# Attention head output: folding the four partial sums by a PE transpose and a VectorE reduce instead of a selector matmul

A Trainium2 kernel in raw Bass, reviewed for correctness before it was run.

## The reference

~~~python
import numpy as np
import jax
import jax.numpy as jnp
def _softmax(x, axis=-1):
    return jax.nn.softmax(x, axis=axis)
def _gelu(x):
    return jax.nn.gelu(x, approximate=True)
def _silu(x):
    return jax.nn.silu(x)
def _sigmoid(x):
    return jax.nn.sigmoid(x)
def _layernorm(x, axis=-1, eps=1e-05):
    m = jnp.mean(x, axis=axis, keepdims=True)
    v = jnp.var(x, axis=axis, keepdims=True)
    return (x - m) / jnp.sqrt(v + eps)
def _scatter_add(tgt, idx, src, axis=0):
    return tgt.at[idx].add(src)
def _segment_sum(src, seg, n):
    return jax.ops.segment_sum(src, seg, n)
kernel_name = 'mk_macaron_d1_jaxref_r4_947964'
def setup_inputs(seed: int=0):
    np.random.seed(seed)
    _w = jnp.asarray
    def _L0_attn_setup():
        import jax, jax.numpy as jnp
        import numpy as np
        B, S, E, H = (2, 512, 256, 16)
        HD = E // H
        def _rope_tables(seq_len, head_dim, dtype=jnp.float32):
            i = jnp.arange(head_dim // 2, dtype=dtype)
            angles = jnp.power(jnp.asarray(10000.0, dtype), 2.0 * i / head_dim)
            theta = jnp.arange(seq_len, dtype=dtype)[:, None] * angles[None, :]
            cos = jnp.cos(theta)[None, :, None, :]
            sin = jnp.sin(theta)[None, :, None, :]
            return (cos, sin)
        def _apply_rope(t, cos, sin):
            tr, ti = (t[..., 0::2], t[..., 1::2])
            out_r = tr * cos - ti * sin
            out_i = tr * sin + ti * cos
            return jnp.stack([out_r, out_i], axis=-1).reshape(t.shape)
        key = jax.random.key(seed)
        ks = jax.random.split(key, 5)
        x = jax.random.normal(ks[0], (B, S, E), dtype=jnp.float32)
        w_q = jax.random.normal(ks[1], (H * HD, E), dtype=jnp.float32) * 0.02
        w_k = jax.random.normal(ks[2], (H * HD, E), dtype=jnp.float32) * 0.02
        w_v = jax.random.normal(ks[3], (H * HD, E), dtype=jnp.float32) * 0.02
        w_o = jax.random.normal(ks[4], (E, H * HD), dtype=jnp.float32) * 0.02
        return {'x': x, 'w_q': w_q, 'w_k': w_k, 'w_v': w_v, 'w_o': w_o}
    _L0_attn_in = _L0_attn_setup()
    def _L0_ffn_setup():
        import jax, jax.numpy as jnp
        import numpy as np
        BLOCK = 16
        _GRID = jnp.array([0.0, 0.5, 1.0, 1.5, 2.0, 3.0, 4.0, 6.0], dtype=jnp.float32)
        _MID = jnp.array([0.25, 0.75, 1.25, 1.75, 2.5, 3.5, 5.0], dtype=jnp.float32)
        def fp4_quant_dequant(x):
            shape = x.shape
            xb = x.reshape(shape[:-1] + (shape[-1] // BLOCK, BLOCK))
            scale = jnp.max(jnp.abs(xb), axis=-1, keepdims=True) / 6.0
            scale = jnp.maximum(scale, jnp.float32(1e-12))
            xn = xb / scale
            idx = jnp.searchsorted(_MID, jnp.abs(xn))
            q = _GRID[idx] * jnp.sign(xn) * scale
            return q.reshape(shape)
        def fp4_linear(x, w):
            xq = fp4_quant_dequant(x)
            wq = fp4_quant_dequant(w)
            return jnp.einsum('bsk,nk->bsn', xq, wq)
        key = jax.random.key(seed)
        k1, k2, k3, k4 = jax.random.split(key, 4)
        H, I = (256, 704)
        x = jax.random.normal(k1, (4, 1024, H), dtype=jnp.float32)
        w_gate = jax.random.normal(k2, (I, H), dtype=jnp.float32) * 0.02
        w_up = jax.random.normal(k3, (I, H), dtype=jnp.float32) * 0.02
        w_down = jax.random.normal(k4, (H, I), dtype=jnp.float32) * 0.02
        return {'x': x, 'w_gate': w_gate, 'w_up': w_up, 'w_down': w_down}
    _L0_ffn_in = _L0_ffn_setup()
    _d = {'L0_attn_x': _L0_attn_in['x'], 'L0_attn_w_q': _L0_attn_in['w_q'], 'L0_attn_w_k': _L0_attn_in['w_k'], 'L0_attn_w_v': _L0_attn_in['w_v'], 'L0_attn_w_o': _L0_attn_in['w_o'], 'L0_ffn_w_gate': _L0_ffn_in['w_gate'], 'L0_ffn_w_up': _L0_ffn_in['w_up'], 'L0_ffn_w_down': _L0_ffn_in['w_down']}
    _x0 = _d['L0_attn_x']
    _d['L0_attn_x'] = jax.random.normal(jax.random.fold_in(jax.random.key(seed), 1), (1, 4096, 256), dtype=_x0.dtype)
    del _x0
    return _d
def reference(L0_attn_x, L0_attn_w_q, L0_attn_w_k, L0_attn_w_v, L0_attn_w_o, L0_ffn_w_gate, L0_ffn_w_up, L0_ffn_w_down):
    def _L0_attn_ref(x, w_q, w_k, w_v, w_o):
        import jax, jax.numpy as jnp
        import numpy as np
        B, S, E, H = (2, 512, 256, 16)
        HD = E // H
        def _rope_tables(seq_len, head_dim, dtype=jnp.float32):
            i = jnp.arange(head_dim // 2, dtype=dtype)
            angles = jnp.power(jnp.asarray(10000.0, dtype), 2.0 * i / head_dim)
            theta = jnp.arange(seq_len, dtype=dtype)[:, None] * angles[None, :]
            cos = jnp.cos(theta)[None, :, None, :]
            sin = jnp.sin(theta)[None, :, None, :]
            return (cos, sin)
        def _apply_rope(t, cos, sin):
            tr, ti = (t[..., 0::2], t[..., 1::2])
            out_r = tr * cos - ti * sin
            out_i = tr * sin + ti * cos
            return jnp.stack([out_r, out_i], axis=-1).reshape(t.shape)
        b, s, _ = x.shape
        q = (x @ w_q.T).reshape(b, s, H, HD)
        k = (x @ w_k.T).reshape(b, s, H, HD)
        v = (x @ w_v.T).reshape(b, s, H, HD)
        cos, sin = _rope_tables(s, HD, x.dtype)
        q = _apply_rope(q, cos, sin)
        k = _apply_rope(k, cos, sin)
        att = jnp.einsum('bqhd,bkhd->bhqk', q, k) / jnp.sqrt(jnp.asarray(HD, x.dtype))
        att = jax.nn.softmax(att, axis=-1)
        y = jnp.einsum('bhqk,bkhd->bqhd', att, v).reshape(b, s, H * HD)
        return y @ w_o.T
    def _L0_ffn_ref(x, w_gate, w_up, w_down):
        import jax, jax.numpy as jnp
        import numpy as np
        BLOCK = 16
        _GRID = jnp.array([0.0, 0.5, 1.0, 1.5, 2.0, 3.0, 4.0, 6.0], dtype=jnp.float32)
        _MID = jnp.array([0.25, 0.75, 1.25, 1.75, 2.5, 3.5, 5.0], dtype=jnp.float32)
        def fp4_quant_dequant(x):
            shape = x.shape
            xb = x.reshape(shape[:-1] + (shape[-1] // BLOCK, BLOCK))
            scale = jnp.max(jnp.abs(xb), axis=-1, keepdims=True) / 6.0
            scale = jnp.maximum(scale, jnp.float32(1e-12))
            xn = xb / scale
            idx = jnp.searchsorted(_MID, jnp.abs(xn))
            q = _GRID[idx] * jnp.sign(xn) * scale
            return q.reshape(shape)
        def fp4_linear(x, w):
            xq = fp4_quant_dequant(x)
            wq = fp4_quant_dequant(w)
            return jnp.einsum('bsk,nk->bsn', xq, wq)
        gate = fp4_linear(x, w_gate)
        y = fp4_linear(x, w_up)
        h = jax.nn.silu(gate) * y
        return fp4_linear(h, w_down)
    x = L0_attn_x
    x = x + 0.5 * _L0_ffn_ref(_layernorm(x, axis=-1), L0_ffn_w_gate, L0_ffn_w_up, L0_ffn_w_down)
    x = x + _L0_attn_ref(_layernorm(x, axis=-1), L0_attn_w_q, L0_attn_w_k, L0_attn_w_v, L0_attn_w_o)
    x = x + 0.5 * _L0_ffn_ref(_layernorm(x, axis=-1), L0_ffn_w_gate, L0_ffn_w_up, L0_ffn_w_down)
    return x
_drawn_inputs = setup_inputs
def setup_inputs(seed=0):
    import zlib
    import numpy as np
    out = dict(_drawn_inputs(seed))
    spreads = {}
    factors = {'L0_attn_w_q': 8.0, 'L0_attn_w_k': 8.0, 'L0_attn_w_v': 8.0, 'L0_attn_w_o': 8.0}
    for name, (base, spread) in spreads.items():
        noise = np.random.default_rng([zlib.crc32(name.encode()), seed]).standard_normal(out[name].shape)
        drawn = base * np.exp(spread * noise) if base else spread * noise
        out[name] = jnp.asarray(drawn.astype(out[name].dtype))
    for name, factor in factors.items():
        out[name] = (out[name] * factor).astype(out[name].dtype)
    return out
~~~

## The kernel before

This version passed the check below.

Parts that the change does not touch are left out, as marked.

~~~python
from contextlib import ExitStack
import concourse.bass as bass
from concourse import mybir
F32 = mybir.dt.float32
BF16 = mybir.dt.bfloat16
U32 = mybir.dt.uint32
ALU = mybir.AluOpType
ACT = mybir.ActivationFunctionType
AX = mybir.AxisListType
P = 128
TOK = 4096
E = 256
KE = E // P
NT = TOK // P
HEADS = 16
HD = E // HEADS
INNER = 704
BLOCK = 16
XB = E // BLOCK
HB = INNER // BLOCK
HALF = INNER // 2
WG = 88
NG = INNER // WG
KI = 6
LAST = INNER - 5 * P
EPS = 1e-5
NP = 3
Q_RUNS = [(0, 0, 3), (3, 0, 2), (5, 0, 1)]
K_RUNS = [(0, 0, 1), (1, 0, 1), (2, 0, 1), (3, 1, 1), (4, 1, 1), (5, 2, 1)]
ROWS = HD * 6
SHIFT = 2
QB = 512
NQB = TOK // QB
QT = QB // P
KT = TOK // P
UNITS = HEADS * NQB
VW = 32
EXPONENT = 0x7F800000
MAGIC = 1.5 * 2.0 ** 22
NUDGE = 1.0 - 2.0 ** -22
def wait(engine, sem, value):
    if not isinstance(value, int) or value > 0:
        engine.wait_ge(sem, value)
def blocks(ap):
    return ap.rearrange("p (b k) -> p b k", k=BLOCK)
class Quant:
    STEPS = 7
    def __init__(self, src, n, amax, scale, inv, t, e, codes, step, done, base):
        self.src, self.n, self.amax, self.scale, self.inv = src, n, amax, scale, inv
        self.t, self.e, self.codes, self.step, self.done, self.base = t, e, codes, step, done, base
    def spread(self, ap):
        return ap.unsqueeze(2).to_broadcast([ap.shape[0], self.n, BLOCK])
def quantise(v, *quants):
    for k in range(Quant.STEPS + 1):
        for q in quants:
# ... lines 56 to 61 left out
            elif k == 2:
                ins = v.reciprocal(q.inv, q.scale)
            elif k == 3:
                ins = v.scalar_tensor_tensor(blocks(q.t), blocks(q.src), NUDGE, q.spread(q.inv),
                                             ALU.mult, ALU.mult)
            elif k == 4:
# ... lines 68 to 70 left out
            elif k == 6:
                ins = v.tensor_tensor(q.t, q.t, q.e, ALU.add)
            else:
                ins = v.tensor_tensor(q.codes, q.t, q.e, ALU.subtract)
# ... lines 75 to 77 left out
def memory(nc, ctx):
    m = Layout()
    def sb(name, shape, dt=F32):
        return ctx.enter_context(nc.sbuf_tensor(name, shape, dt))
    m.x = sb("x", [P, NT, E])
    m.ident = sb("ident", [P, P])
    m.w_gu = sb("w_gu", [P, KE, 2 * INNER])
    m.w_dn = sb("w_dn", [P, KI, E])
    m.v = sb("v", [P, KT, HEADS, HD])
    m.y = sb("y", [P, UNITS, QT, HD])
    m.stats = sb("stats", [P, NT, 6])
    m.mean = sb("mean", [P, NT, 2])
    m.rstd = sb("rstd", [P, NT])
    return m
def prepare(nc, m, w_gate, w_up, w_down, x_in, ident_in):
    with ExitStack() as ctx:
        def sb(name, shape, dt=F32):
            return ctx.enter_context(nc.sbuf_tensor(name, shape, dt))
# ... lines 96 to 99 left out
        amax = sb("wp_amax", [P, nb])
        inv = sb("wp_inv", [P, nb])
        scale = [sb(f"wp_scale{i}", [P, nb]) for i in range(3)]
        t = sb("wp_t", [P, NG * E])
        e = sb("wp_e", [P, NG * E])
        r = sb("wp_r", [P, NG * E])
        ps = ctx.enter_context(nc.psum_tensor("wp_ps", [P, 4, 4 * P], F32))
        s_load = [ctx.enter_context(nc.semaphore(f"wp_load{i}")) for i in range(4)]
        s_x = ctx.enter_context(nc.semaphore("wp_x"))
        s_step = ctx.enter_context(nc.semaphore("wp_step"))
        s_code = ctx.enter_context(nc.semaphore("wp_code"))
        s_quant = ctx.enter_context(nc.semaphore("wp_quant"))
        s_turn = ctx.enter_context(nc.semaphore("wp_turn"))
        s_copy = ctx.enter_context(nc.semaphore("wp_copy"))
# ... lines 114 to 128 left out
        def _(sp):
            sp.dma_start(wg[:], w_gate.rearrange("(g p) k -> p g k", p=WG)).then_inc(s_load[0], 16)
            sp.dma_start(wu[:], w_up.rearrange("(g p) k -> p g k", p=WG)).then_inc(s_load[1], 16)
            sp.dma_start(wd[:], w_down.rearrange("(g p) k -> p g k", p=P)).then_inc(s_load[2], 16)
            sp.dma_start(m.ident[:], ident_in).then_inc(s_load[3], 16)
            sp.dma_start(m.x[:], x_in.rearrange("(t p) k -> p t k", p=P)).then_inc(s_x, 16)
        @block.vector
        def _(v):
            for i, (w, rows, n) in enumerate(mats):
# ... lines 138 to 140 left out
                quantise(v, Quant(w[:].rearrange("p g k -> p (g k)"), n, amax[0:rows, 0:n],
                                  scale[i][0:rows, 0:n], inv[0:rows, 0:n], t[0:rows, 0:n * BLOCK],
                                  e[0:rows, 0:n * BLOCK], r[0:rows, 0:n * BLOCK], s_step, s_code,
                                  Quant.STEPS * i))
# ... lines 145 to 155 left out
        def _(pe):
            pe.wait_ge(s_load[3], 16)
            for n, (i, src, rows, cols, _) in enumerate(turns):
                pe.wait_ge(s_quant, i + 1)
                if n >= 4:
                    pe.wait_ge(s_copy, n - 3)
                pe.transpose(ps[0:cols, n % 4, 0:rows], src, m.ident[0:rows, 0:rows]).then_inc(s_turn, 1)
        @block.scalar
        def _(a):
# ... lines 165 to 167 left out
def layernorm_stats(nc, m, name):
    with ExitStack() as ctx:
        root = ctx.enter_context(nc.sbuf_tensor(name + "_root", [P, NT], F32))
        s_step = ctx.enter_context(nc.semaphore(name + "_step"))
        s_var = ctx.enter_context(nc.semaphore(name + "_var"))
        s_root = ctx.enter_context(nc.semaphore(name + "_root"))
        block = ctx.enter_context(nc.Block())
        @block.vector
        def _(v):
            for t in range(NT):
                v.bn_aggr(m.mean[:, t, :], m.stats[:, t, :]).then_inc(s_step, 1)
            v.wait_ge(s_step, NT)
            v.tensor_scalar(root[:], m.mean[:, :, 1], EPS, None, ALU.add).then_inc(s_var, 1)
            v.wait_ge(s_root, 1)
            v.reciprocal(m.rstd[:], root[:]).then_inc(s_step, 1)
        @block.scalar
        def _(a):
            a.wait_ge(s_var, 1)
            a.activation(root[:], root[:], ACT.Sqrt).then_inc(s_root, 1)
def ffn(nc, m, name, out=None):
    with ExitStack() as ctx:
        def sb(n, shape, dt=F32):
            return ctx.enter_context(nc.sbuf_tensor(f"{name}_{n}", shape, dt))
        def sem(n):
            return ctx.enter_context(nc.semaphore(f"{name}_{n}"))
# ... lines 193 to 203 left out
        ps_x = ctx.enter_context(nc.psum_tensor(name + "_ps_x", [P, 512], F32))
        ps_gu = ctx.enter_context(nc.psum_tensor(name + "_ps_gu", [P, 4, 512], F32))
        ps_h = ctx.enter_context(nc.psum_tensor(name + "_ps_h", [P, 2, 512], F32))
        ps_d = ctx.enter_context(nc.psum_tensor(name + "_ps_d", [P, 512], F32))
        s_x_step, s_h_step, s_xn = sem("x_step"), sem("h_step"), sem("xn")
        s_x_codes, s_x_quant, s_x_turn, s_x_copy = (sem("x_" + n) for n in ("codes", "quant", "turn", "copy"))
        s_gate, s_up, s_silu, s_h = sem("gate"), sem("up"), sem("silu"), sem("h")
        s_h_codes, s_h_quant, s_h_turn, s_h_copy = (sem("h_" + n) for n in ("codes", "quant", "turn", "copy"))
        s_down, s_added, s_out = sem("down"), sem("added"), sem("out")
        block = ctx.enter_context(nc.Block())
        gate = ps_gu[:, 0:2, 0:HALF]
        up = ps_gu[:, 2:4, 0:HALF]
        @block.vector
        def _(v):
# ... lines 218 to 230 left out
            def h_codes(i):
                v.wait_ge(s_h, i + 1)
                wait(v, s_h_quant, i)
                return Quant(h[:], HB, h_amax[:], h_scale[:], h_inv[:], h_t[:], h_e[:], h_r[:],
                             s_h_step, s_h_codes, Quant.STEPS * i)
            def add(i):
                v.wait_ge(s_down, i + 1)
                v.scalar_tensor_tensor(m.x[:, i, :], ps_d[:, 0:E], 0.5, m.x[:, i, :],
                                       ALU.mult, ALU.add).then_inc(s_added, 1)
                if out is None:
                    v.wait_ge(s_added, i + 1)
# ... lines 242 to 252 left out
            with v.Fori(2, NT - 3) as i:
                hidden(i)
                quantise(v, h_codes(i), x_codes(i + 2))
                add(i - 2)
                normalise(i + 3)
            for i in range(NT - 3, NT):
# ... lines 259 to 261 left out
                else:
                    quantise(v, h_codes(i))
                add(i - 2)
            add(NT - 2)
            add(NT - 1)
        @block.gpsimd
        def _(g):
# ... lines 269 to 289 left out
        def _(pe):
            def turn_x(i):
                pe.wait_ge(s_x_quant, i + 1)
                wait(pe, s_x_copy, i)
                for k in range(KE):
                    mm = pe.transpose(ps_x[:, k * P:(k + 1) * P], x_q[:, k * P:(k + 1) * P], m.ident[:])
                mm.then_inc(s_x_turn, 1)
            def product(c):
                for k in range(KE):
                    mm = pe.matmul(ps_gu[:, c, 0:HALF], x_turned[:, k, :],
                                   m.w_gu[:, k, c * HALF:(c + 1) * HALF], start=(k == 0), stop=(k == KE - 1))
                return mm
            def gate_product(i):
                pe.wait_ge(s_x_copy, i + 1)
# ... lines 304 to 310 left out
            def turn_h(i):
                pe.wait_ge(s_h_quant, i + 1)
                wait(pe, s_h_copy, i)
                for c in range(KI):
                    n = P if c < KI - 1 else LAST
                    mm = pe.transpose(ps_h[0:n, c // 4, (c % 4) * P:(c % 4 + 1) * P],
                                      h_q[:, c * P:c * P + n], m.ident[:])
                mm.then_inc(s_h_turn, 1)
            def down(i):
                pe.wait_ge(s_h_copy, i + 1)
                wait(pe, s_added, i)
                for c in range(KI):
                    n = P if c < KI - 1 else LAST
                    mm = pe.matmul(ps_d[:, 0:E], h_turned[0:n, c, :], m.w_dn[0:n, c, :],
                                   start=(c == 0), stop=(c == KI - 1))
                mm.then_inc(s_down, 1)
            turn_x(0)
            for i in range(2):
# ... lines 329 to 379 left out
def project(nc, m, wqkv, cos_in, sin_in, q_parts, k_parts):
    with ExitStack() as ctx:
        def sb(n, shape, dt=F32):
            return ctx.enter_context(nc.sbuf_tensor("pj_" + n, shape, dt))
        def sem(n):
            return ctx.enter_context(nc.semaphore("pj_" + n))
        G = E // P
        J = 2 * G
        w = sb("w", [P, KE, 3 * E])
        xn = sb("xn", [P, QT, E])
        x_turned = sb("x_turned", [P, QT, KE, P])
        cos, sin = sb("cos", [P, NT, HD]), sb("sin", [P, NT, HD])
        straight, crossed, rot = (sb(n, [P, 2, 2 * E]) for n in ("straight", "crossed", "rot"))
        rest = sb("rest", [P, J, QB])
        parts = sb("parts", [P, J, NP, QB], BF16)
        ps_x = ctx.enter_context(nc.psum_tensor("pj_ps_x", [P, 512], F32))
        ps_v = ctx.enter_context(nc.psum_tensor("pj_ps_v", [P, 512], F32))
        ps_qk = ctx.enter_context(nc.psum_tensor("pj_ps_qk", [P, 2, 2 * E], F32))
        ps_job = ctx.enter_context(nc.psum_tensor("pj_ps_job", [P, J, QB], F32))
        s_load, s_norm, s_turn, s_copy, s_qkv, s_vcopy = (
            sem(n) for n in ("load", "norm", "turn", "copy", "qkv", "vcopy"))
        s_prod, s_rot, s_rturn, s_p0, s_rest, s_p1, s_p2 = (
            sem(n) for n in ("prod", "rot", "rturn", "p0", "rest", "p1", "p2"))
        s_put = [sem(f"put{j}") for j in range(J)]
        block = ctx.enter_context(nc.Block())
        def heads(ap):
            return ap.rearrange("p (h d) -> p h d", d=HD)
        def pairs(ap, which):
            return ap.rearrange("p (h i two) -> p h i two", two=2, i=HD // 2)[:, :, :, which]
        @block.sync
        def _(sp):
            sp.dma_start(w[:], wqkv.rearrange("(k p) n -> p k n", p=P)).then_inc(s_load, 16)
            sp.dma_start(cos[:], cos_in).then_inc(s_load, 16)
            sp.dma_start(sin[:], sin_in).then_inc(s_load, 16)
            with sp.Fori(0, NQB) as c:
                for j in range(J):
                    sp.wait_ge(s_p2, J * c + j + 1)
                    dst = (q_parts, k_parts)[j // G]
                    sp.dma_start(dst[c, j % G], parts[:, j, :, :]).then_inc(s_put[j], 16)
            for j in range(J):
                sp.wait_ge(s_put[j], 16 * NQB)
        @block.tensor
        def _(pe):
            def turn_x(n, t):
                pe.wait_ge(s_norm, n + 1)
                wait(pe, s_copy, n)
                for k in range(KE):
                    mm = pe.transpose(ps_x[:, k * P:(k + 1) * P], xn[:, t, k * P:(k + 1) * P], m.ident[:])
                mm.then_inc(s_turn, 1)
            def qkv(n, t):
                pe.wait_ge(s_copy, n + 1)
# ... lines 431 to 435 left out
                for k in range(KE):
                    mm = pe.matmul(ps_v[:, 0:E], x_turned[:, t, k, :], w[:, k, 2 * E:3 * E],
                                   start=(k == 0), stop=(k == KE - 1))
                mm.then_inc(s_qkv, 1)
            def turn_rot(n, t, c):
                pe.wait_ge(s_rot, n + 1)
                if t == 0:
                    wait(pe, s_rest, J * c)
                for j in range(J):
                    mm = pe.transpose(ps_job[:, j, t * P:(t + 1) * P], rot[:, t % 2, j * P:(j + 1) * P],
                                      m.ident[:])
                mm.then_inc(s_rturn, 1)
            def chunk(c, first=False, last=False):
                for t in range(QT):
# ... lines 450 to 456 left out
            turn_x(0, 0)
            chunk(0, first=True)
            with pe.Fori(1, NQB - 1) as c:
                chunk(c)
            chunk(NQB - 1, last=True)
            turn_rot(NT - 1, QT - 1, NQB - 1)
        @block.vector
        def _(v):
# ... lines 465 to 468 left out
            def rotate(n, t):
# ... lines 470 to 472 left out
                v.tensor_tensor(heads(straight[:, b, :]), heads(ps_qk[:, b, :]),
                                cos[:, n, :].unsqueeze(1).to_broadcast([P, 2 * HEADS, HD]), ALU.mult)
                for d in range(2):
                    ins = v.tensor_tensor(pairs(crossed[:, b, :], d), pairs(ps_qk[:, b, :], 1 - d),
                                          sin[:, n, d * (HD // 2):(d + 1) * (HD // 2)].unsqueeze(1)
                                          .to_broadcast([P, 2 * HEADS, HD // 2]), ALU.mult)
                ins.then_inc(s_prod, 1)
            def rests(c):
# ... lines 481 to 493 left out
            for n in range(2):
                normalise(n, n)
            chunk(0, first=True)
            with v.Fori(1, NQB - 1) as c:
                chunk(c)
            chunk(NQB - 1, last=True)
            rests(NQB - 1)
        @block.gpsimd
        def _(g):
            def add(n, t):
                b = t % 2
                g.wait_ge(s_prod, n + 1)
                wait(g, s_rturn, n - 1)
                g.tensor_tensor(rot[:, b, :], straight[:, b, :], crossed[:, b, :], ALU.add).then_inc(s_rot, 1)
            def third(c, j):
                g.wait_ge(s_p1, J * c + j + 1)
                g.tensor_tensor(parts[:, j, 2, :], rest[:, j, :], parts[:, j, 1, :],
                                ALU.subtract).then_inc(s_p2, 1)
            def chunk(c, first=False):
                for t in range(QT):
                    add(QT * c + t, t)
                    if not first:
                        if t in (1, 2):
                            third(c - 1, 2 * t - 2)
                            third(c - 1, 2 * t - 1)
            chunk(0, first=True)
            with g.Fori(1, NQB) as c:
                chunk(c)
# ... lines 522 to 524 left out
        def _(a):
# ... lines 526 to 547 left out
                        if t == 0:
                            for j in range(J):
                                first_part(c - 1, j)
                        elif t < 3:
                            second_part(c - 1, 2 * t - 2)
                            second_part(c - 1, 2 * t - 1)
            copy_x(0, 0)
            chunk(0, first=True)
            with a.Fori(1, NQB - 1) as c:
                chunk(c)
            chunk(NQB - 1, last=True)
            for j in range(J):
                first_part(NQB - 1, j)
            for j in range(J):
                second_part(NQB - 1, j)
def attend(nc, m, sel_in, q_parts, k_parts):
    with ExitStack() as ctx:
        def sb(n, shape, dt=F32):
            return ctx.enter_context(nc.sbuf_tensor("at_" + n, shape, dt))
        def sem(n):
            return ctx.enter_context(nc.semaphore("at_" + n))
        keys = sb("keys", [P, 2, TOK], BF16)
        q_max = sb("q_max", [P, 2, QB], BF16)
        q_exp = sb("q_exp", [P, 2, QB], BF16)
        vh = sb("vh", [P, 2, KT, VW])
        probs = sb("probs", [P, 8, QB])
        maxes = sb("maxes", [P, 2, QT, 4])
        neg = sb("neg", [P, QT])
        shift = sb("shift", [P, 32], BF16)
        shift_t = sb("shift_t", [P, 2, 32], BF16)
        sums = sb("sums", [P, QB])
        sel = sb("sel", [P, HD + 1])
        inv = sb("inv", [P, QT])
        warm = sb("warm", [P, 1])
        ps_max = ctx.enter_context(nc.psum_tensor("at_ps_max", [P, 2, 1024], F32))
        ps_exp = ctx.enter_context(nc.psum_tensor("at_ps_exp", [P, 2, 512], F32))
        ps_sum = ctx.enter_context(nc.psum_tensor("at_ps_sum", [P, 512], F32))
        ps_out = ctx.enter_context(nc.psum_tensor("at_ps_out", [P, 512], F32))
        out_ps = ps_out[:, 0:QT * 32].rearrange("p (i d) -> p i d", d=32)
        s_init, s_sel = sem("init"), sem("sel")
        s_keys = [sem("keys0"), sem("keys1")]
        s_q_max = [sem("q_max0"), sem("q_max1")]
        s_q_exp = [sem("q_exp0"), sem("q_exp1")]
        s_scored, s_reduced = sem("scored"), sem("reduced")
        s_neg, s_parts, s_shift = (sem(n) for n in ("neg", "parts", "shift"))
        s_shifted = sem("shifted")
        s_exp = sem("exp")
        s_weighted = sem("weighted")
        s_inv = sem("inv")
        s_sums, s_turned, s_y = sem("sums"), sem("turned"), sem("y")
        s_vh, s_vh_one = sem("vh"), sem("vh_one")
        block = ctx.enter_context(nc.Block())
        Q_LOADS = 16 * len(Q_RUNS)
        Q_EXP_LOADS = Q_LOADS + 16 * 4
        K_LOADS = 16 * len(K_RUNS)
        PAIRS = 16
        GROUPS = KT // 4
        @block.sync
        def _(sp):
            sp.dma_start(sel[:], sel_in).then_inc(s_sel, 16)
            def load_keys(h, slot):
                for row, first, n in K_RUNS:
                    sp.dma_start(keys[row * HD:(row + n) * HD, slot, :],
                                 k_parts[h, first:first + n, :, :]).then_inc(s_keys[slot], 16)
            def load_q(buffer, sems, h, j, slot):
                for row, first, n in Q_RUNS:
                    sp.dma_start(buffer[row * HD:(row + n) * HD, slot, :],
                                 q_parts[h + j // NQB, j % NQB, first:first + n, :, :]).then_inc(sems[slot], 16)
            def put_shift(u, slot):
                sp.wait_ge(s_shift, u + 1)
                for b in range(4):
                    sp.dma_start(q_exp[ROWS:ROWS + SHIFT, slot, :]
                                 .rearrange("s (i q) -> s i q", i=QT)[:, :, 32 * b:32 * b + 32],
                                 shift_t[32 * b:32 * b + SHIFT * QT, slot, :]).then_inc(s_q_exp[slot], 16)
            def step(h, j, slot, last=False):
# ... lines 623 to 647 left out
            for j in range(NQB):
                step(HEADS - 1, j, 1, last=True)
        @block.gpsimd
        def _(g):
            g.memset(keys[ROWS:P, :, :], 1.0).then_inc(s_init, 1)
            g.wait_ge(s_init, 1)
            g.memset(shift[:], 0.0).then_inc(s_init, 1)
            g.memset(sums[:], 0.0).then_inc(s_sums, 1)
            for slot in range(2):
                g.memset(vh[:, slot, :, HD:HD + 1], 1.0).then_inc(s_vh_one, 1)
                g.memset(vh[:, slot, :, HD + 1:VW], 0.0).then_inc(s_vh_one, 1)
            for slot in range(2):
                g.tensor_copy(vh[:, slot, :, 0:HD], m.v[:, :, slot, :]).then_inc(s_vh, 1)
            def split(u):
                g.wait_ge(s_neg, 2 * u + 2)
                g.tensor_tensor(shift[:, QT:2 * QT], neg[:], shift[:, 0:QT], ALU.subtract).then_inc(s_parts, 1)
            def copy_v(h, slot):
                g.wait_ge(s_weighted, GROUPS * NQB * (h - 1))
                g.tensor_copy(vh[:, slot, :, 0:HD], m.v[:, :, h, :]).then_inc(s_vh, 1)
            for u in range(NQB + 4):
                split(u)
# ... lines 669 to 680 left out
        def _(pe):
            def score(u, n, slot, key_slot):
                i, c = n // 8, n % 8
                pair = n // 2
                if n % 2 == 0:
                    wait(pe, s_reduced, PAIRS * u + pair - 1)
                mm = pe.matmul(ps_max[:, pair % 2, (n % 2) * 512:(n % 2 + 1) * 512],
                               q_max[0:ROWS, slot, i * P:(i + 1) * P],
                               keys[0:ROWS, key_slot, c * 512:(c + 1) * 512], start=True, stop=True)
                if n % 2:
                    mm.then_inc(s_scored, 1)
            def shifted(u, t, slot, key_slot):
                pe.wait_ge(s_exp, KT * u + t + 1)
                pe.matmul(ps_exp[:, t % 2, :], keys[0:ROWS + SHIFT, key_slot, t * P:(t + 1) * P],
                          q_exp[0:ROWS + SHIFT, slot, :], start=True, stop=True).then_inc(s_shifted, 1)
            def weigh(u, g, vslot):
                pe.wait_ge(s_exp, KT * u + 4 * g + 4 + 2)
                if g == 0:
                    pe.wait_ge(s_sums, u + 1)
                for q in range(4):
                    t = 4 * g + q
                    mm = pe.matmul(ps_sum[32 * q:32 * q + VW, :], vh[:, vslot, t, :], probs[:, t % 8, :],
                                   start=(g == 0), stop=(g == GROUPS - 1), tile_position=(0, 32 * q))
                mm.then_inc(s_weighted, 1)
            def finish(u):
                pe.wait_ge(s_sums, u + 2)
                pe.wait_ge(s_y, u + 2)
                for i in range(QT):
                    mm = pe.matmul(out_ps[:, i, 0:HD + 1], sums[:, i * P:(i + 1) * P], sel[:],
                                   start=True, stop=True)
                mm.then_inc(s_turned, 1)
            def begin(u, r, k, uses, before=None, k_before=None):
                pe.wait_ge(s_q_exp[r], Q_EXP_LOADS * (uses + 1))
                for q in range(4):
                    shifted(u, q, r, k)
                    if q == 1 and before is not None:
                        weigh(before, GROUPS - 1, k_before)
            def step(h, u, r, k, half, uses, tail=None):
                score_k = k if tail is None else 1 - k
                score_keys = half + 1 if tail is None else half + 1 + k
                pe.wait_ge(s_vh, h + 1)
                pe.wait_ge(s_q_max[r], Q_LOADS * (uses + 2))
                pe.wait_ge(s_keys[score_k], K_LOADS * score_keys)
                for g in range(1, GROUPS + 1):
                    if g < GROUPS:
# ... lines 726 to 733 left out
                    if g == 2:
                        finish(u - 1)
            def last_step(u, r, k, uses, more):
                for g in range(1, GROUPS):
                    for q in range(4):
                        shifted(u, 4 * g + q, r, k)
                        if q == 1:
                            weigh(u, g - 1, k)
                    if g == 2:
                        finish(u - 1)
                if more:
                    begin(u + 1, 1 - r, k, uses + r, u, k)
                else:
                    weigh(u, GROUPS - 1, k)
                    finish(u)
            pe.wait_ge(s_sel, 16)
            pe.wait_ge(s_init, 2)
            pe.wait_ge(s_vh_one, 4)
            pe.wait_ge(s_keys[0], K_LOADS)
            for u in range(2):
                pe.wait_ge(s_q_max[u], Q_LOADS)
                for n in range(2 * PAIRS):
                    score(u, n, u, 0)
            begin(0, 0, 0, 0)
            def head(h, k, half, last=False):
                with pe.Fori(0, NQB // 2 - 1) as j:
                    for r in range(2):
                        step(h, NQB * h + 2 * j + r, r, k, half, (NQB // 2) * h + j)
                for r in range(2):
                    u, uses = NQB * h + NQB - 2 + r, (NQB // 2) * h + NQB // 2 - 1
                    if last:
                        last_step(u, r, k, uses, more=(r == 0))
                    else:
                        step(h, u, r, k, half, uses, tail=r)
            with pe.Fori(0, HEADS // 2 - 1) as half:
                for k in range(2):
                    head(2 * half + k, k, half)
            half = HEADS // 2 - 1
            head(2 * half, 0, half)
            head(2 * half + 1, 1, half, last=True)
        @block.scalar
        def _(a):
            a.wait_ge(s_sel, 16)
            a.activation(warm[:], sel[:, 0:1], ACT.Exp).then_inc(s_exp, 2)
            def copy_sums(u):
                a.wait_ge(s_weighted, GROUPS * (u + 1))
                a.wait_ge(s_turned, u + 1)
                a.copy(sums[:], ps_sum[:]).then_inc(s_sums, 1)
            def unit(u):
                for t in range(KT):
                    a.wait_ge(s_shifted, KT * u + t + 1)
                    if t % 4 == 0:
                        wait(a, s_weighted, GROUPS * u + t // 4 - 1)
                    a.activation(probs[:, t % 8, :], ps_exp[:, t % 2, :], ACT.Exp, scale=0.25).then_inc(s_exp, 1)
                    if t == 3 and (not isinstance(u, int) or u > 0):
                        copy_sums(u - 1)
            unit(0)
            with a.Fori(1, UNITS) as u:
                unit(u)
            copy_sums(UNITS - 1)
        @block.vector
        def _(v):
            v.memset(inv[:], 0.0).then_inc(s_y, 2)
            def transposed_shift(u, slot, before):
                v.wait_ge(s_parts, u + 1)
                wait(v, s_q_exp[slot], Q_EXP_LOADS * before)
                v.transpose(shift_t[:, slot, :], shift[:]).then_inc(s_shift, 1)
            def result(u):
                v.wait_ge(s_turned, u + 2)
                v.reciprocal(inv[:], out_ps[:, :, HD]).then_inc(s_inv, 1)
                v.wait_ge(s_inv, u + 1)
                v.tensor_tensor(m.y[:, u, :, :], out_ps[:, :, 0:HD],
                                inv[:].unsqueeze(2).to_broadcast([P, QT, HD]), ALU.mult).then_inc(s_y, 1)
            def maximum(u, slot, pair, done=None):
                for n in range(PAIRS):
                    v.wait_ge(s_scored, PAIRS * u + n + 1)
                    v.tensor_reduce(maxes[:, slot, n // 4, n % 4:n % 4 + 1], ps_max[:, n % 2, :], AX.X,
                                    ALU.max).then_inc(s_reduced, 1)
                    if n == 2 and (not isinstance(u, int) or u > 0):
                        transposed_shift(u - 1, 1 - slot, pair + slot - 1)
                    if n == 8 and done is not None:
                        result(done)
                v.wait_ge(s_reduced, PAIRS * (u + 1))
                wait(v, s_shift, u)
                v.tensor_reduce(neg[:], maxes[:, slot, :, :], AX.X, ALU.max, negate=True).then_inc(s_neg, 1)
                v.tensor_reduce(shift[:, 0:QT], maxes[:, slot, :, :], AX.X, ALU.max, negate=True).then_inc(s_neg, 1)
            maximum(0, 0, 0)
            maximum(1, 1, 0)
# ... lines 822 to 829 left out
def add_attention(nc, m, wo):
    with ExitStack() as ctx:
        def sb(n, shape, dt=F32):
            return ctx.enter_context(nc.sbuf_tensor("wo_" + n, shape, dt))
        def sem(n):
            return ctx.enter_context(nc.semaphore("wo_" + n))
        w = sb("w", [P, KE, E])
        tile = sb("tile", [P, QT, HEADS, HD])
        turned = sb("turned", [P, QT, KE * P])
        ps_t = ctx.enter_context(nc.psum_tensor("wo_ps_t", [P, QT, 512], F32))
        ps_o = ctx.enter_context(nc.psum_tensor("wo_ps_o", [P, QT, 512], F32))
        s_w, s_tile, s_turn, s_copy, s_out, s_add = (sem(n) for n in ("w", "tile", "turn", "copy", "out", "add"))
        block = ctx.enter_context(nc.Block())
        y = m.y[:].rearrange("p (h c) i d -> p h c i d", c=NQB)
        @block.sync
        def _(sp):
            sp.dma_start(w[:], wo.rearrange("(k p) n -> p k n", p=P)).then_inc(s_w, 16)
        @block.tensor
        def _(pe):
            def chunk(c):
                for i in range(QT):
# ... lines 851 to 853 left out
                    for k in range(KE):
                        mm = pe.transpose(ps_t[:, i, k * P:(k + 1) * P],
                                          tile[:, i, :, :].rearrange("p h d -> p (h d)")[:, k * P:(k + 1) * P],
                                          m.ident[:])
                    mm.then_inc(s_turn, 1)
                for i in range(QT):
                    n = QT * c + i
                    pe.wait_ge(s_copy, n + 1)
                    wait(pe, s_add, n - QT + 1)
                    for k in range(KE):
                        mm = pe.matmul(ps_o[:, i, 0:E], turned[:, i, k * P:(k + 1) * P], w[:, k, :],
                                       start=(k == 0), stop=(k == KE - 1))
                    mm.then_inc(s_out, 1)
            pe.wait_ge(s_w, 16)
            chunk(0)
# ... lines 869 to 882 left out
        def _(g):
            def chunk(c):
                for i in range(QT):
                    n = QT * c + i
                    wait(g, s_turn, n - QT + 1)
                    g.tensor_copy(tile[:, i, :, :], y[:, :, c, i, :]).then_inc(s_tile, 1)
            chunk(0)
            with g.Fori(1, NQB) as c:
                chunk(c)
        @block.vector
        def _(v):
            def chunk(c):
                for i in range(QT):
                    n = QT * c + i
                    v.wait_ge(s_out, n + 1)
                    v.tensor_tensor(m.x[:, n, :], ps_o[:, i, 0:E], m.x[:, n, :], ALU.add).then_inc(s_add, 1)
                    v.wait_ge(s_add, n + 1)
                    v.bn_stats(m.stats[:, n, :], m.x[:, n, :])
            with v.Fori(0, NQB) as c:
                chunk(c)
def macaron(nc, x, w_gate, w_up, w_down, wqkv, wo, cos, sin, ident, sel, out):
    q_parts = nc.dram_tensor("q_parts", [NP, E, TOK], BF16).ap()
    k_parts = nc.dram_tensor("k_parts", [NP, E, TOK], BF16).ap()
    with ExitStack() as ctx:
        m = memory(nc, ctx)
        prepare(nc, m, w_gate, w_up, w_down, x, ident)
        layernorm_stats(nc, m, "ln1")
        ffn(nc, m, "ffn1")
        layernorm_stats(nc, m, "ln2")
        project(nc, m, wqkv, cos, sin, *(a.rearrange("n (g d) (c q) -> c g d n q", d=P, q=QB)
                                         for a in (q_parts, k_parts)))
        attend(nc, m, sel, q_parts.rearrange("n (h d) (c q) -> h c n d q", d=HD, q=QB),
               k_parts.rearrange("n (h d) q -> h n d q", d=HD))
        add_attention(nc, m, wo)
        layernorm_stats(nc, m, "ln3")
        ffn(nc, m, "ffn2", out.rearrange("(t p) k -> t p k", p=P))
def kernel(**inputs):
    import numpy as np
    import concourse.bacc as bacc
    from concourse.bass_utils import run_bass_kernel_spmd
    def w(name):
        return np.asarray(inputs["L0_" + name])
    angles = np.power(np.float32(10000.0), np.float32(2.0) * np.arange(HD // 2, dtype=np.float32) / np.float32(HD))
    theta = np.arange(TOK, dtype=np.float32)[:, None] * angles[None, :]
    cos = np.repeat(np.cos(theta), 2, axis=1).reshape(NT, P, HD).transpose(1, 0, 2)
    sin = np.concatenate([-np.sin(theta), np.sin(theta)], axis=1).reshape(NT, P, HD).transpose(1, 0, 2)
    sel = np.tile(np.eye(VW, HD + 1, dtype=np.float32), (P // VW, 1))
    arrays = {
        "x": w("attn_x").reshape(TOK, E),
        "w_gate": w("ffn_w_gate"), "w_up": w("ffn_w_up"), "w_down": w("ffn_w_down"),
        "wqkv": np.concatenate([w("attn_w_q").T, w("attn_w_k").T, w("attn_w_v").T], axis=1),
        "wo": w("attn_w_o").T,
        "cos": cos, "sin": sin, "ident": np.eye(P, dtype=np.float32), "sel": sel,
    }
    arrays = {n: np.ascontiguousarray(a) for n, a in arrays.items()}
    nc = bacc.Bacc("TRN2", target_bir_lowering=False, num_devices=1)
    args = {n: nc.dram_tensor("in_" + n, a.shape, mybir.dt.from_np(a.dtype), kind="ExternalInput").ap()
            for n, a in arrays.items()}
    out = nc.dram_tensor("out", (TOK, E), F32, kind="ExternalOutput").ap()
    macaron(nc, out=out, **args)
    r = run_bass_kernel_spmd(nc, [{"in_" + n: a for n, a in arrays.items()}], core_ids=[0])
    return r.results[0]["out"].reshape(1, TOK, E)
~~~

## The change

Each attention unit leaves four 32-row partial results in `ps_sum`, one per column tile, and these have to be added and turned to query-major order. The earlier code did both with one matmul against a 0/1 selector loaded from DRAM. This version transposes `sums` against the identity already in SBUF and lets VectorE add the four groups into a new tile `total`, from which the reciprocal and the normalised output are taken. It drops the selector input and its load, and it frees `ps_out` for the next unit as soon as the reduce has read it.

~~~diff
--- before.py
+++ after.py
@@ -559,9 +559,9 @@
             for j in range(J):
                 first_part(NQB - 1, j)
             for j in range(J):
                 second_part(NQB - 1, j)
-def attend(nc, m, sel_in, q_parts, k_parts):
+def attend(nc, m, q_parts, k_parts):
     with ExitStack() as ctx:
         def sb(n, shape, dt=F32):
             return ctx.enter_context(nc.sbuf_tensor("at_" + n, shape, dt))
         def sem(n):
@@ -575,26 +575,26 @@
         neg = sb("neg", [P, QT])
         shift = sb("shift", [P, 32], BF16)
         shift_t = sb("shift_t", [P, 2, 32], BF16)
         sums = sb("sums", [P, QB])
-        sel = sb("sel", [P, HD + 1])
+        total = sb("total", [P, QT, HD + 1])
         inv = sb("inv", [P, QT])
         warm = sb("warm", [P, 1])
         ps_max = ctx.enter_context(nc.psum_tensor("at_ps_max", [P, 2, 1024], F32))
         ps_exp = ctx.enter_context(nc.psum_tensor("at_ps_exp", [P, 2, 512], F32))
         ps_sum = ctx.enter_context(nc.psum_tensor("at_ps_sum", [P, 512], F32))
         ps_out = ctx.enter_context(nc.psum_tensor("at_ps_out", [P, 512], F32))
-        out_ps = ps_out[:, 0:QT * 32].rearrange("p (i d) -> p i d", d=32)
-        s_init, s_sel = sem("init"), sem("sel")
+        out_ps = ps_out[:].rearrange("p (i g d) -> p i d g", i=QT, g=4)[:, :, 0:HD + 1, :]
+        s_init = sem("init")
         s_keys = [sem("keys0"), sem("keys1")]
         s_q_max = [sem("q_max0"), sem("q_max1")]
         s_q_exp = [sem("q_exp0"), sem("q_exp1")]
         s_scored, s_reduced = sem("scored"), sem("reduced")
         s_neg, s_parts, s_shift = (sem(n) for n in ("neg", "parts", "shift"))
         s_shifted = sem("shifted")
         s_exp = sem("exp")
         s_weighted = sem("weighted")
-        s_inv = sem("inv")
+        s_total, s_inv = sem("total"), sem("inv")
         s_sums, s_turned, s_y = sem("sums"), sem("turned"), sem("y")
         s_vh, s_vh_one = sem("vh"), sem("vh_one")
         block = ctx.enter_context(nc.Block())
         Q_LOADS = 16 * len(Q_RUNS)
@@ -603,9 +603,8 @@
         PAIRS = 16
         GROUPS = KT // 4
         @block.sync
         def _(sp):
-            sp.dma_start(sel[:], sel_in).then_inc(s_sel, 16)
             def load_keys(h, slot):
                 for row, first, n in K_RUNS:
                     sp.dma_start(keys[row * HD:(row + n) * HD, slot, :],
                                  k_parts[h, first:first + n, :, :]).then_inc(s_keys[slot], 16)
@@ -703,12 +702,11 @@
                                    start=(g == 0), stop=(g == GROUPS - 1), tile_position=(0, 32 * q))
                 mm.then_inc(s_weighted, 1)
             def finish(u):
                 pe.wait_ge(s_sums, u + 2)
-                pe.wait_ge(s_y, u + 2)
+                pe.wait_ge(s_total, u + 2)
                 for i in range(QT):
-                    mm = pe.matmul(out_ps[:, i, 0:HD + 1], sums[:, i * P:(i + 1) * P], sel[:],
-                                   start=True, stop=True)
+                    mm = pe.transpose(ps_out[:, i * P:(i + 1) * P], sums[:, i * P:(i + 1) * P], m.ident[:])
                 mm.then_inc(s_turned, 1)
             def begin(u, r, k, uses, before=None, k_before=None):
                 pe.wait_ge(s_q_exp[r], Q_EXP_LOADS * (uses + 1))
                 for q in range(4):
@@ -745,9 +743,8 @@
                     begin(u + 1, 1 - r, k, uses + r, u, k)
                 else:
                     weigh(u, GROUPS - 1, k)
                     finish(u)
-            pe.wait_ge(s_sel, 16)
             pe.wait_ge(s_init, 2)
             pe.wait_ge(s_vh_one, 4)
             pe.wait_ge(s_keys[0], K_LOADS)
             for u in range(2):
@@ -772,10 +769,9 @@
             head(2 * half, 0, half)
             head(2 * half + 1, 1, half, last=True)
         @block.scalar
         def _(a):
-            a.wait_ge(s_sel, 16)
-            a.activation(warm[:], sel[:, 0:1], ACT.Exp).then_inc(s_exp, 2)
+            a.activation(warm[:], m.ident[:, 0:1], ACT.Exp).then_inc(s_exp, 2)
             def copy_sums(u):
                 a.wait_ge(s_weighted, GROUPS * (u + 1))
                 a.wait_ge(s_turned, u + 1)
                 a.copy(sums[:], ps_sum[:]).then_inc(s_sums, 1)
@@ -792,18 +788,21 @@
                 unit(u)
             copy_sums(UNITS - 1)
         @block.vector
         def _(v):
-            v.memset(inv[:], 0.0).then_inc(s_y, 2)
+            v.memset(inv[:], 0.0).then_inc(s_total, 2)
             def transposed_shift(u, slot, before):
                 v.wait_ge(s_parts, u + 1)
                 wait(v, s_q_exp[slot], Q_EXP_LOADS * before)
                 v.transpose(shift_t[:, slot, :], shift[:]).then_inc(s_shift, 1)
             def result(u):
                 v.wait_ge(s_turned, u + 2)
-                v.reciprocal(inv[:], out_ps[:, :, HD]).then_inc(s_inv, 1)
+                wait(v, s_y, u)
+                v.tensor_reduce(total[:], out_ps, AX.X, ALU.add).then_inc(s_total, 1)
+                v.wait_ge(s_total, u + 3)
+                v.reciprocal(inv[:], total[:, :, HD]).then_inc(s_inv, 1)
                 v.wait_ge(s_inv, u + 1)
-                v.tensor_tensor(m.y[:, u, :, :], out_ps[:, :, 0:HD],
+                v.tensor_tensor(m.y[:, u, :, :], total[:, :, 0:HD],
                                 inv[:].unsqueeze(2).to_broadcast([P, QT, HD]), ALU.mult).then_inc(s_y, 1)
             def maximum(u, slot, pair, done=None):
                 for n in range(PAIRS):
                     v.wait_ge(s_scored, PAIRS * u + n + 1)
@@ -899,9 +898,9 @@
                     v.wait_ge(s_add, n + 1)
                     v.bn_stats(m.stats[:, n, :], m.x[:, n, :])
             with v.Fori(0, NQB) as c:
                 chunk(c)
-def macaron(nc, x, w_gate, w_up, w_down, wqkv, wo, cos, sin, ident, sel, out):
+def macaron(nc, x, w_gate, w_up, w_down, wqkv, wo, cos, sin, ident, out):
     q_parts = nc.dram_tensor("q_parts", [NP, E, TOK], BF16).ap()
     k_parts = nc.dram_tensor("k_parts", [NP, E, TOK], BF16).ap()
     with ExitStack() as ctx:
         m = memory(nc, ctx)
@@ -910,9 +909,9 @@
         ffn(nc, m, "ffn1")
         layernorm_stats(nc, m, "ln2")
         project(nc, m, wqkv, cos, sin, *(a.rearrange("n (g d) (c q) -> c g d n q", d=P, q=QB)
                                          for a in (q_parts, k_parts)))
-        attend(nc, m, sel, q_parts.rearrange("n (h d) (c q) -> h c n d q", d=HD, q=QB),
+        attend(nc, m, q_parts.rearrange("n (h d) (c q) -> h c n d q", d=HD, q=QB),
                k_parts.rearrange("n (h d) q -> h n d q", d=HD))
         add_attention(nc, m, wo)
         layernorm_stats(nc, m, "ln3")
         ffn(nc, m, "ffn2", out.rearrange("(t p) k -> t p k", p=P))
@@ -925,15 +924,14 @@
     angles = np.power(np.float32(10000.0), np.float32(2.0) * np.arange(HD // 2, dtype=np.float32) / np.float32(HD))
     theta = np.arange(TOK, dtype=np.float32)[:, None] * angles[None, :]
     cos = np.repeat(np.cos(theta), 2, axis=1).reshape(NT, P, HD).transpose(1, 0, 2)
     sin = np.concatenate([-np.sin(theta), np.sin(theta)], axis=1).reshape(NT, P, HD).transpose(1, 0, 2)
-    sel = np.tile(np.eye(VW, HD + 1, dtype=np.float32), (P // VW, 1))
     arrays = {
         "x": w("attn_x").reshape(TOK, E),
         "w_gate": w("ffn_w_gate"), "w_up": w("ffn_w_up"), "w_down": w("ffn_w_down"),
         "wqkv": np.concatenate([w("attn_w_q").T, w("attn_w_k").T, w("attn_w_v").T], axis=1),
         "wo": w("attn_w_o").T,
-        "cos": cos, "sin": sin, "ident": np.eye(P, dtype=np.float32), "sel": sel,
+        "cos": cos, "sin": sin, "ident": np.eye(P, dtype=np.float32),
     }
     arrays = {n: np.ascontiguousarray(a) for n, a in arrays.items()}
     nc = bacc.Bacc("TRN2", target_bir_lowering=False, num_devices=1)
     args = {n: nc.dram_tensor("in_" + n, a.shape, mybir.dt.from_np(a.dtype), kind="ExternalInput").ap()
~~~

## The check

The check is the build for the chip, then a run in the instruction-level simulator with its race detector on. The run must end, and the outputs must be finite and agree with the reference within bounds. The ways it can end:

A. it passes
B. a data race: two accesses to the same memory (SBUF, PSUM or DRAM) that nothing orders, a PSUM bank conflict among them
C. a semaphore race: a wait that different increments can meet, or an increment or clear that is not ordered with a wait and can change what the wait sees
D. deadlock or hang: instructions wait on each other for ever, whether the build finds the cycle, the simulator stops, or the run times out
E. NaN or inf turns up in an output or on the way
F. wrong values: finite, but they differ from the reference by more than the check allows
G. a read of memory that was never written or still holds another tile's data, or an access out of bounds
H. the build refuses the kernel: no space, an operand or instruction that the hardware rules do not allow, or a check of the builder such as low-precision accumulation
I. the chip stops the program with an error

## The review, before the run

**Layout.** `pe.transpose(ps_out[:, i * P:(i + 1) * P], ...)` puts row 32g+d of `sums` at column 128i+32g+d. The view `"p (i g d) -> p i d g"` with i=4, g=4 infers d=32, and 4·4·32 = 512 is exactly the bank. After the slice `0:HD + 1` the reduce input is [128, 4, 17, 4]. AX.X removes the innermost g, which matches `total` [128, 4, 17]. Three free dims fit a 4-D operand. `total[:, :, HD]` is [P, QT], the shape of `inv`.

**`ps_out`.** PE writes it and VectorE reads it.
- The reduce waits for `s_turned >= u + 2`. That semaphore counts finish(-1), finish(0) and so on, so the value means finish(u) is complete.
- finish(u) waits for `s_total >= u + 2`. The memset gives 2 and each reduce gives 1, so s_total is u+2 after result(u-1) and PE cannot overwrite an unread bank.
- finish(-1) and finish(0) both pass on the memset's 2 with no reader between them. finish(0) also needs `s_sums >= 2`, which comes from copy_sums(0), which waits for finish(-1).
- reciprocal and tensor_tensor no longer read PSUM, so releasing the bank at the reduce is sound.

**`total` and `inv`.** This is the place that deserves the least trust. At the tail, in finish(126) and finish(127), where no score wait on `s_reduced` covers it, finish(u) no longer implies that unit u-1's multiply has ended, so `s_turned` no longer protects these two tiles.
- `wait(v, s_y, u)` replaces that protection. `s_y` now starts at 0 and rises by one per result, so it is u exactly when result(u-1) has finished reading `total` and `inv`.
- The reduce reaches the reciprocal through `s_total >= u + 3` = 2 + (u+1), which the unit's own reduce completes. For u=0 the value 3 also requires the memset of `inv`.
- The reciprocal reaches the multiply through `s_inv >= u + 1`.
- All of these increments come from VectorE in program order, so no other increment can meet these waits.

**Other users of `s_y`.** The only visible consumer, finish, was moved to `s_total`. A stale wait with the old base of 2 in an omitted line would hang. The eight omitted lines at the end of the vector block have to hold the remaining `maximum` loop and the last results, and the omitted PE, SP and GpSimd lines deal with scores, loads, shifts and `copy_v`.

**Deadlock.** finish waits for an earlier event than before (the reduce instead of the multiply). The new VectorE waits concern only earlier VectorE instructions. At the end, finish(127) needs `s_total >= 129`, which result(126) gives. result(127) needs `s_turned >= 129`, and finish(-1) to finish(127) give 129.

**`sums`.** copy_sums(u) still waits for `s_turned >= u + 1`. All 128 rows are defined: the GpSimd memset covers finish(-1), and later the four VW=32 tiles cover ps_sum, with columns 17 to 31 of `vh` set to zero.

**Removed selector.** `warm` now reads `m.ident[:, 0:1]`. The identity's load was awaited by PE in `prepare`, and the later blocks already rely on block ends to order data across engines, as `m.v` shows. `s_exp` still gets its 2. The `macaron` and `attend` signatures, the array dict and the call agree.

**Space.** SBUF goes up by about 200 bytes per partition, to roughly 165 KB with the resident tensors. PSUM stays at 4+2+1+1 = 8 banks. One semaphore is added and one removed.

**Hardware rules.** The fp32 transpose with `m.ident` is the form already used in `project` and `ffn`. Successive transposes into one bank accumulate nothing, so, as the Trainium skill's PSUM page explains, clearing the written bits does no harm. The reduce has a single PSUM input. The multiply has two SBUF inputs that both start at partition 0.

**Numerics.** An fp32 transpose and a four-term fp32 sum replace a matmul with a 0/1 matrix, so accuracy should be no worse.

Chances: A 93%, B 1.5%, C 1%, D 1.5%, E 0.3%, F 1%, G 0.5%, H 1%, I 0.2%.
Forecast: A

## The result

The version passed the check.

## Why

The change holds because the old semaphore `s_y` was split in two: `s_total` releases the bank and orders the reduce before the reciprocal, and `s_y` guards `total` and `inv` between units.

**PE against VectorE on `ps_out`.** The reader is now the reduce alone: `v.tensor_reduce(total[:], out_ps, AX.X, ALU.add).then_inc(s_total, 1)`. It starts after `v.wait_ge(s_turned, u + 2)`. finish(-1) gives the first count and finish(u) gives count u+2, on the last of its four transposes, so all four are in the bank.

In the other direction, finish(u) has `pe.wait_ge(s_total, u + 2)`. The memset gives 2 and the reduces of units 0 to u-1 give u more. finish(1) therefore needs 3, which only result(0)'s reduce supplies. Because `reciprocal` and `tensor_tensor` now read `total`, nothing on VectorE touches the bank between that increment and the next unit's reduce. Had either still read `out_ps`, the early release would have let PE write under it.

**`total` and `inv` between units.** For finish(126) and finish(127), PE may now run finish(u) while the multiply of unit u-1 is unfinished, so `s_turned` no longer covers these tiles there. `wait(v, s_y, u)` does. The multiply adds one to `s_y` per unit from 0, so u means that result(u-1) has read both tiles. Without that line, no wait would tie the reduce's overwrite of `total` directly to the end of the previous multiply. Program order alone is not a general substitute: the Trainium skill's VectorE page reports stale reads after a write between two consecutive VectorE instructions with no semaphore between them. Where `maximum` calls `result`, other VectorE instructions stand between the multiply and the next reduce, and no run without the line was made.

**Inside one unit.** The reciprocal waits for `s_total` at u+3, which is 2 for the memset plus u+1 reduces. With u+2 in that place the wait would already be met before this unit's reduce, and the reciprocal would race it. The multiply waits for `s_inv` at u+1.

**The starting credit.** `v.memset(inv[:], 0.0).then_inc(s_total, 2)` lets finish(-1) and finish(0) pass. Suppose the 2 had stayed on `s_y`. In unit 0, PE reaches finish(-1) and waits for `s_total` to be 1. The first increment would come from result(0)'s reduce, which stands behind `v.wait_ge(s_turned, u + 2)` and so needs finish(-1) and finish(0). Neither side could move. This variant was not run.

**Values.** Row 32g+d of `sums` arrives at column 128i+32g+d of `ps_out`. The view `"p (i g d) -> p i d g"` puts g innermost, AX.X adds the four groups, and `0:HD + 1` keeps the 16 value columns and the column of ones. The dropped selector, `np.tile(np.eye(VW, HD + 1, ...))`, formed the same sum. An order of `i d g` inside the split would have added neighbouring features instead, giving wrong numbers in `total`.

**Defined bytes.** The transpose reads all 128 rows of `sums`. `g.memset(sums[:], 0.0)` covers finish(-1). Later, `a.copy(sums[:], ps_sum[:])` copies four column tiles of 32 rows, whose unused columns come from `vh`, set to zero.

**What stays open.** The pass says that these orders and values held together in one simulated run. No run shows any of the waits removed, so which of them are strictly necessary rests on the counts above. Whether the new form is faster is not shown, and neither is the size of the error against the reference.

## On a chip

Time and rounding on silicon remain open, since nothing shown ran on a chip. The reduce steps 32 fp32 elements between its innermost reads of PSUM, and the code does not say what that costs. PE and VectorE share the bank of `ps_out`, but by the counts in the code the semaphores keep them apart, so no bank collision is expected there.

## The review in hindsight

The review called a pass, and the step that decided it was seeing what the earlier release takes away at finish(126) and finish(127): "finish(u) no longer implies that unit u-1's multiply has ended, so `s_turned` no longer protects these two tiles." It then closed that gap with `wait(v, s_y, u)` and counted `s_y` from its new start at 0.

It also worked the starting credit through finish(-1) and finish(0), where two writes of the bank pass with no reader between them, and counted the tail to 129 on both `s_total` and `s_turned`. Its layout check went down to column numbers, so the regrouping was worked out by index and not taken on trust.

It said openly that a wait on the old base of `s_y` in an omitted line would hang. The pass rules that out for this run.

## What to carry to other kernels

When a buffer is released earlier than before, list every other tile that the old, later release also protected, and find the new wait for each. When a semaphore with a starting credit is split, recount both halves from zero and check every wait that used the old base. On VectorE, check that a semaphore orders the write of a tile before its later read, because program order alone does not make a read after a write safe, and look for the wait that covers the tile's reuse as well. When a reduce replaces a selector matmul, follow one row to its column number through the rearranged view.
